# A change to a kernel

A Trainium2 kernel in raw Bass. Each change is traced through the code before it is run; then its result is given, and at the end why.

## The inputs

From the reference program:

~~~python
kernel_name = 'mk_gnn_preln_d1_gnn_r64_0878eb'
_drawn_inputs = setup_inputs
def setup_inputs(seed: int=0):
    np.random.seed(seed)
    _w = jnp.asarray
    def _rec_inputs():
        import jax
        import jax.numpy as jnp
        _gk = jax.random.key(seed)
        x = -0.000202 + 1 * jax.random.normal(jax.random.fold_in(_gk, 1), (100000, 64), jnp.float32)
        src = jax.random.randint(jax.random.fold_in(_gk, 2), (25000,), 0, 100000, jnp.int32)
        dst = jax.random.randint(jax.random.fold_in(_gk, 3), (25000,), 0, 100000, jnp.int32)
        _o = jnp.argsort(dst, stable=True)
        src = src[_o]
        dst = dst[_o]
        edge_attr_32 = 0.000189758 + 1.00013 * jax.random.normal(jax.random.fold_in(_gk, 11), (25000, 32), jnp.float32)
        return (x, src, dst, edge_attr_32)
    x, src, dst, edge_attr_32 = _rec_inputs()
    def _L0_gnn_setup():
        import jax, jax.numpy as jnp
        import numpy as np
        N_NODES = 100000
        N_EDGES = 25000
        NODE_F = 64
        EDGE_F = 32
        BN_EPS = 1e-05
        key = jax.random.key(seed)
        ks = jax.random.split(key, 8)
        in_dim = 2 * NODE_F + EDGE_F
        scale = 1.0 / np.sqrt(in_dim)
        return {'node_attrs': jax.random.normal(ks[0], (N_NODES, NODE_F), jnp.float32), 'edge_index': jax.random.randint(ks[1], (2, N_EDGES), 0, N_NODES, jnp.int64), 'edge_attrs': jax.random.normal(ks[2], (N_EDGES, EDGE_F), jnp.float32), 'W_f': jax.random.normal(ks[3], (in_dim, NODE_F), jnp.float32) * scale, 'b_f': jnp.zeros((NODE_F,), jnp.float32), 'W_s': jax.random.normal(ks[4], (in_dim, NODE_F), jnp.float32) * scale, 'b_s': jnp.zeros((NODE_F,), jnp.float32), 'gamma': jnp.ones((NODE_F,), jnp.float32), 'beta': jnp.zeros((NODE_F,), jnp.float32)}
    _L0_gnn_all = _L0_gnn_setup()
    _L0_gnn_in = {k: v for k, v in _L0_gnn_all.items() if k in ('W_f', 'b_f', 'W_s', 'b_s', 'gamma', 'beta')}
    del _L0_gnn_all
    return {'x': x, 'src': src, 'dst': dst, 'edge_attr_32': edge_attr_32, 'L0_gnn_W_f': _L0_gnn_in['W_f'], 'L0_gnn_b_f': _L0_gnn_in['b_f'], 'L0_gnn_W_s': _L0_gnn_in['W_s'], 'L0_gnn_b_s': _L0_gnn_in['b_s'], 'L0_gnn_gamma': _L0_gnn_in['gamma'], 'L0_gnn_beta': _L0_gnn_in['beta']}
def setup_inputs(seed=0):
    import zlib
    import numpy as np
    out = dict(_drawn_inputs(seed))
    spreads = {'L0_gnn_b_f': (0.0, 0.8),
     'L0_gnn_b_s': (0.0, 0.8),
     'L0_gnn_gamma': (1.0, 0.2),
     'L0_gnn_beta': (0.0, 0.1)}
    factors = {}
    for name, (base, spread) in spreads.items():
        noise = np.random.default_rng([zlib.crc32(name.encode()), seed]).standard_normal(out[name].shape)
        drawn = base * np.exp(spread * noise) if base else spread * noise
        out[name] = jnp.asarray(drawn.astype(out[name].dtype))
    for name, factor in factors.items():
        out[name] = (out[name] * factor).astype(out[name].dtype)
    return out
~~~

## The kernel

This version passes the check below. Parts that the changes do not touch are left out, as marked.

~~~python
from contextlib import ExitStack
import concourse.bass as bass
from concourse import mybir
F32 = mybir.dt.float32
BF16 = mybir.dt.bfloat16
I32 = mybir.dt.int32
ALU = mybir.AluOpType
ACT = mybir.ActivationFunctionType
AX = mybir.AxisListType
P = 128
# ... lines 11 to 17 stand in the diff
E_COLS = EDGES // P
E_REST = EDGES - P * E_COLS
ALL_TILES = E_COLS + 1
GROUPS = ALL_TILES // TILES
LAST = GROUPS - 1
N_ROWS = NODES // P
N_REST = NODES - P * N_ROWS
LAST_ROWS = N_ROWS - BULK * LAST
UNROLL = 6
ITERS = LAST // UNROLL
SKEW = UNROLL - 1
STEPS = GROUPS + SKEW
# ... lines 30 to 39 stand in the diff
K_BLK = 32
BLOCKS = [(r, min(S_BLK, SPILL * BULK - r)) for r in range(0, SPILL * BULK, S_BLK)]
SPILLED_BLOCKS = len(BLOCKS)
BLOCKS += [(r, min(K_BLK, N_ROWS - r)) for r in range(SPILL * BULK, N_ROWS, K_BLK)]
NB = len(BLOCKS)
M_BUFS = 9
SQ_ROWS = 16
SQ_BUFS = 3
Y_ROWS = 32
BANK_ROWS = 8
SPLIT = 3
class Group:
    def __init__(self, it, off):
        self.it, self.off = it, off
    def back(self, n):
        return Group(self.it, self.off - n)
    @property
    def known(self):
        return isinstance(self.it, int)
    @property
    def n(self):
        return self.it * UNROLL + self.off
    def slot(self, ring):
        return self.off % ring
    def uses(self, ring):
        return self.it * (UNROLL // ring) + self.off // ring
    def exists(self):
        return not self.known or 0 <= self.n < GROUPS
    def nodes(self):
        return not self.known or SKEW <= self.n < STEPS
    @property
    def first_row(self):
        return 0 if self.exists() else GATHERED
    @property
    def end_row(self):
        return ROWS if self.nodes() else GATHERED
def wait_group(eng, sem, g, per=1):
    if not g.known or g.n >= 0:
        eng.wait_ge(sem, per * (g.n + 1) if per > 1 else g.n + 1)
def in_steps(g):
    return not g.known or 0 <= g.n < STEPS
def run_groups(eng, step, extra):
    for u in range(UNROLL):
        step(Group(0, u))
    with eng.Fori(1, ITERS) as it:
        for u in range(UNROLL):
            step(Group(it, u))
    for u in range(GROUPS - LAST + extra):
        step(Group(ITERS, u))
def build(nc, x, src, dst, ea, w_f, b_f, w_s, b_s, gamma, beta, out, msgs, y_spill):
    x_rows = x[0:P * N_ROWS, :].rearrange("(p r) f -> p r f", p=P)
    ea_tiles = ea[0:P * E_COLS, :].rearrange("(p t) f -> p t f", p=P)
    m_rows = msgs[0:P * N_ROWS, :].rearrange("(p r) f -> p r f", p=P)
    out_rows = out[0:P * N_ROWS, :].rearrange("(p r) f -> p r f", p=P)
    with ExitStack() as outer:
        def sem(name):
            return outer.enter_context(nc.semaphore(name))
        def keep(name, shape, dt=F32):
            return outer.enter_context(nc.sbuf_tensor(name, shape, dt))
        y_kept = keep("y_kept", [P, KEPT_ROWS, F])
        ones = keep("ones", [P, P])
        ident = keep("ident", [P, P])
        eps_col = keep("eps_col", [P, 1])
        one_col = keep("one_col", [P, 1])
        msg_sum = keep("msg_sum", [P, F])
        stage_one(nc, sem, x, src, dst, ea, w_f, b_f, w_s, b_s, msgs, y_spill,
                  x_rows, ea_tiles, m_rows, y_kept, ones, ident, eps_col, one_col, msg_sum)
        stage_two(nc, sem, msgs, y_spill, gamma, beta, out, m_rows, out_rows,
                  y_kept, ones, ident, eps_col, msg_sum)
def stage_one(nc, sem, x, src, dst, ea, w_f, b_f, w_s, b_s, msgs, y_spill,
              x_rows, ea_tiles, m_rows, y_kept, ones, ident, eps_col, one_col, msg_sum):
    with ExitStack() as ctx:
        def sb(name, shape, dt=F32):
            return ctx.enter_context(nc.sbuf_tensor(name, shape, dt))
        def ps(name, shape):
            return ctx.enter_context(nc.psum_tensor(name, shape, F32))
        ids = sb("ids", [P, 2, ALL_TILES], I32)
        src_f = sb("src_f", [P, ALL_TILES])
# ... lines 118 to 124 stand in the diff
        b_row = sb("b_row", [1, TILES, 2 * F])
        own = sb("own", [P, UNROLL, TILES])
        gidx = sb("gidx", [P, UNROLL, 2, TILES], I32)
        xg = sb("xg", [P, SLOTS, ROWS, F])
        eas = sb("eas", [P, SLOTS, TILES, EF])
# ... lines 130 to 134 left out
        row_rstd = sb("row_rstd", [P, ROWS])
        z_t = sb("z_t", [P, TILES, P])
        ea_t = sb("ea_t", [P, P])
        spl = sb("spl", [P, TILES, 2 * F])
# ... lines 139 to 146 stand in the diff
        comb = sb("comb", [P, UNROLL, TILES, F])
        ps_z = ps("ps_z", [P, TILES, P])
        ps_e = ps("ps_e", [P, P])
# ... lines 150 to 156 stand in the diff
        w_cleared = sem("w_cleared")
        masks_set = sem("masks_set")
        masks_made = sem("masks_made")
        consts = sem("consts")
        prep = sem("prep")
        zeros_set = sem("zeros_set")
        table_zeroed = sem("table_zeroed")
        x_loaded = [sem(f"x_loaded{i}") for i in range(SLOTS)]
        ea_loaded = [sem(f"ea_loaded{i}") for i in range(SLOTS)]
        gathered = [sem(f"gathered{i}") for i in range(SLOTS)]
# ... lines 167 to 184 left out
        spl_done = sem("spl_done")
        soft_done = sem("soft_done")
        gate_done = sem("gate_done")
# ... lines 188 to 194 stand in the diff
        moved_done = sem("moved_done")
        target_done = sem("target_done")
        accumulated = sem("accumulated")
        slots_free = sem("slots_free")
# ... lines 199 to 203 left out
        def _(sp):
            for c, v in enumerate((src, dst)):
                sp.dma_start(ids[:, c, 0:E_COLS],
                             v[0:P * E_COLS].rearrange("(p t) -> p t", p=P)).then_inc(ids_loaded, 16)
                sp.dma_start(ids[0:E_REST, c, E_COLS:ALL_TILES],
                             v[P * E_COLS:EDGES].rearrange("(p t) -> p t", t=1)).then_inc(ids_loaded, 16)
                sp.dma_start(ids[E_REST:P, c, E_COLS:ALL_TILES],
                             v[0:P - E_REST].rearrange("(p t) -> p t", t=1)).then_inc(ids_loaded, 16)
            def load_nodes(g):
                slot = g.slot(SLOTS)
                wait_group(sp, y_done, g.back(SLOTS))
                if g.known and g.n == STEPS - 1:
                    sp.dma_start(xg[:, slot, GATHERED:GATHERED + LAST_ROWS, :],
                                 x_rows[:, BULK * LAST:N_ROWS, :]).then_inc(x_loaded[slot], 16)
                    sp.dma_start(xg[0:N_REST, slot, GATHERED + LAST_ROWS, :],
                                 x[P * N_ROWS:NODES, :]).then_inc(x_loaded[slot], 16)
                else:
                    sp.dma_start(xg[:, slot, GATHERED:ROWS, :],
                                 x_rows[:, bass.ds((g.n - SKEW) * BULK, BULK), :]).then_inc(x_loaded[slot], 16)
            def load_edges(g):
                slot = g.slot(SLOTS)
                wait_group(sp, ea_turned, g.back(SLOTS))
                if g.known and g.n == LAST:
                    sp.dma_start(eas[:, slot, 0:TILES - 1, :],
                                 ea_tiles[:, E_COLS - TILES + 1:E_COLS, :]).then_inc(ea_loaded[slot], 16)
                    sp.dma_start(eas[0:E_REST, slot, TILES - 1, :],
                                 ea[P * E_COLS:EDGES, :]).then_inc(ea_loaded[slot], 16)
                    sp.dma_start(eas[E_REST:P, slot, TILES - 1, :],
                                 ea[0:P - E_REST, :]).then_inc(ea_loaded[slot], 16)
# ... lines 233 to 235 left out
            def load(g):
                if g.nodes():
                    load_nodes(g)
                if g.exists():
                    load_edges(g)
# ... lines 241 to 295 stand in the diff
                step(Group(ITERS, u))
            pool.wait_ge(accumulated, 16 * ALL_TILES)
        @block.vector
        def _(dve):
            dve.memset(zeros[:, :], 0.0).then_inc(zeros_set, 1)
            dve.memset(w_e[:, :, :], 0.0).then_inc(w_cleared, 1)
            dve.wait_ge(ids_loaded, 96)
            dve.tensor_copy(gidx[:, 0, :, :], ids[:, :, 0:TILES]).then_inc(staged, 1)
            dve.memset(ones[:, :], 1.0)
# ... lines 305 to 316 stand in the diff
            dve.tensor_tensor(small[:, 3:4], src_f[:, E_COLS:ALL_TILES], small[:, 2:3],
                              ALU.subtract).then_inc(prep, 1)
            dve.wait_ge(prep, 3)
            dve.tensor_scalar(src_f[:, E_COLS:ALL_TILES], small[:, 3:4], small[:, 1:2], small[:, 2:3],
                              ALU.mult, ALU.add).then_inc(prep, 1)
            dve.wait_ge(prep, 4)
            dve.tensor_copy(own[:, 0, :], src_f[:, 0:TILES]).then_inc(own_staged, 1)
            def stage_indices(g):
                dve.tensor_copy(gidx[:, g.slot(UNROLL), :, :],
                                ids[:, :, bass.ds(g.n * TILES, TILES)]).then_inc(staged, 1)
                wait_group(dve, target_done, g.back(UNROLL))
                dve.tensor_copy(own[:, g.slot(UNROLL), :],
                                src_f[:, bass.ds(g.n * TILES, TILES)]).then_inc(own_staged, 1)
            def sums(g):
                slot, rows = g.slot(SLOTS), slice(g.first_row, g.end_row)
                if g.exists():
                    dve.wait_ge(gathered[slot], 16 * GATHERED * g.uses(SLOTS) + 16 * GATHERED)
                if g.nodes():
                    extra = 16 * (X_LAST - 1) if g.known and g.n == STEPS - 1 else 0
                    dve.wait_ge(x_loaded[slot], 16 * (g.uses(SLOTS) - len(range(slot, SKEW, SLOTS))) + 16 + extra)
                wait_group(dve, centred, g.back(1))
                dve.tensor_reduce(row_sum[:, rows], xg[:, slot, rows, :], AX.X, ALU.add).then_inc(summed, 1)
            def centre(g):
                wait_group(dve, summed, g)
                if g.back(2).exists():
                    wait_group(dve, z_turned, g.back(2))
                wait_group(dve, y_done, g.back(2))
                rows = slice(g.first_row, g.end_row)
                dve.scalar_tensor_tensor(
                    out=xc[:, g.slot(2), rows, :],
                    in0=row_sum[:, rows].unsqueeze(2).to_broadcast([P, g.end_row - g.first_row, F]),
                    scalar=-1.0 / F, in1=xg[:, g.slot(SLOTS), rows, :], op0=ALU.mult, op1=ALU.add,
                ).then_inc(centred, 1)
            def sum_squares(g):
                wait_group(dve, squared, g)
# ... lines 352 to 384 stand in the diff
                wait_group(dve, msg_done, g.back(1))
                wait_group(dve, gate_done, g.back(1))
                dve.scalar_tensor_tensor(out=soft[:, :, :], in0=ps_v[g.slot(2)][:, :, :], scalar=0.0, in1=spl[:, :, :],
                                         op0=ALU.max, op1=ALU.add).then_inc(soft_done, 1)
            def normalise(g):
                wait_group(dve, rstd_done, g)
                rows = slice(g.first_row, g.end_row)
                h = xc[:, g.slot(2), rows, :]
                dve.scalar_tensor_tensor(out=h, in0=h, scalar=0.0,
                                         in1=row_rstd[:, rows].unsqueeze(2)
                                         .to_broadcast([P, g.end_row - g.first_row, F]),
                                         op0=ALU.max, op1=ALU.mult).then_inc(h_done, 1)
            def residual(g, spill):
                if not g.nodes():
                    dve.sem_inc(y_done, 1)
# ... lines 400 to 404 left out
                dve.tensor_tensor(y_kept[:, bass.ds(row, BULK), :], xc[:, g.slot(2), GATHERED:ROWS, :],
                                  xg[:, g.slot(SLOTS), GATHERED:ROWS, :], ALU.add).then_inc(y_done, 1)
            def message(g):
                wait_group(dve, gate_done, g)
                wait_group(dve, comb_done, g.back(1))
                dve.tensor_tensor(msg[:, :, :], gate[:, :, :], soft[:, :, F:2 * F], ALU.mult).then_inc(msg_done, 1)
            def step(g, spill):
                if g.back(3).exists():
                    message(g.back(3))
                if g.back(-1).exists():
                    stage_indices(g.back(-1))
                if in_steps(g.back(1)):
                    sum_squares(g.back(1))
                if in_steps(g):
                    sums(g)
                    centre(g)
# ... lines 421 to 431 stand in the diff
            dve.tensor_scalar(w_e[:, :, 0:F], w_e[:, :, 0:F], -1.0, None, ALU.mult)
            dve.tensor_scalar(b_row[:, :, 0:F], b_row[:, :, 0:F], -1.0, None, ALU.mult).then_inc(prep, 1)
            for u in range(1, UNROLL):
                step(Group(0, u), True)
            first_kept = (SPILL + 1 + SKEW) // UNROLL
            with dve.Fori(1, first_kept) as it:
                for u in range(UNROLL):
                    step(Group(it, u), True)
            with dve.Fori(first_kept, ITERS) as it:
                for u in range(UNROLL):
                    step(Group(it, u), False)
            for u in range(STEPS - LAST + 1):
                step(Group(ITERS, u), False)
        @block.scalar
        def _(act):
            act.preload_act_table_set("natural_log_exp_and_others")
            act.wait_ge(zeros_set, 1)
            whole = N_ROWS // BULK * BULK
            def zero_table(u):
                n = whole // ZERO_PARTS
                act.dma_start(m_rows[:, u * n:(u + 1) * n, :].rearrange("p (n r) f -> p n (r f)", r=BULK),
                              zeros[:, :].unsqueeze(1).to_broadcast([P, n // BULK, BULK * F])
                              ).then_inc(table_zeroed, 16)
                if u == ZERO_PARTS - 1:
# ... lines 456 to 464 stand in the diff
                wait_group(act, ssq_done, g.back(1))
                rows = slice(g.first_row, g.end_row)
                act.activation(sq[:, rows, :], xc[:, g.slot(2), rows, :], ACT.Square).then_inc(squared, 1)
            def rstd(g):
                wait_group(act, ssq_done, g)
                wait_group(act, rstd_done, g.back(1))
                rows = slice(g.first_row, g.end_row)
                act.activation(row_lnv[:, rows], row_ssq[:, rows], ACT.Ln, bias=eps_col[:, 0:1],
                               scale=1.0 / F).then_inc(lnv_done, 1)
                wait_group(act, lnv_done, g)
                wait_group(act, h_done, g.back(1))
                act.activation(row_rstd[:, rows], row_lnv[:, rows], ACT.Exp, scale=-0.5).then_inc(rstd_done, 1)
            def gates(g):
                wait_group(act, soft_done, g)
                wait_group(act, msg_done, g.back(1))
                act.activation(gate[:, :, :], soft[:, :, 0:F], ACT.Exp, scale=-1.0).then_inc(gate_done, 1)
# ... lines 481 to 486 left out
            def softplus_log(g):
                wait_group(act, v_done, g)
                wait_group(act, soft_done, g.back(1))
                act.activation(spl[:, :, :], ps_v[g.slot(2)][:, :, :], ACT.Abs).then_inc(spl_steps, 1)
                act.wait_ge(spl_steps, 2 * g.n + 1)
# ... lines 492 to 500 stand in the diff
                row = (g.n - SKEW) * BULK
                act.dma_start(y_spill[:, bass.ds(row, BULK), :],
                              y_kept[:, bass.ds(row, BULK), :]).then_inc(spilled, 16)
            def step(g, spills):
                if in_steps(g.back(1)):
                    rstd(g.back(1))
                if g.back(2).exists():
                    softplus_log(g.back(2))
                if in_steps(g):
                    square(g)
                if g.back(1).exists():
                    copy_turned(g.back(1))
                if g.back(2).exists():
# ... lines 514 to 519 stand in the diff
                zero_table(u)
            act.wait_ge(w_cleared, 1)
            for c, (w, b) in enumerate(((w_f, b_f), (w_s, b_s))):
                cols = slice(c * F, (c + 1) * F)
                act.dma_start(w_z[0:F, cols], w[0:F, :]).then_inc(w_loaded, 16)
                act.dma_start(w_z[F:2 * F, cols], w[F:2 * F, :]).then_inc(w_loaded, 16)
                for j in range(TILES):
                    act.dma_start(w_e[j * EF:(j + 1) * EF, j, cols], w[2 * F:2 * F + EF, :]).then_inc(w_loaded, 16)
                    act.dma_start(b_row[0:1, j, cols], b.rearrange("(a f) -> a f", a=1)).then_inc(w_loaded, 16)
            for u in range(UNROLL):
                for k in range(ZERO_AHEAD + 2 * u, min(ZERO_AHEAD + 2 * u + 2, ZERO_PARTS)):
                    zero_table(k)
                step(Group(0, u), True)
            first_kept = (SPILL + 1 + SKEW) // UNROLL
            with act.Fori(1, first_kept) as it:
                for u in range(UNROLL):
                    step(Group(it, u), True)
            with act.Fori(first_kept, ITERS) as it:
                for u in range(UNROLL):
                    step(Group(it, u), False)
            for u in range(STEPS - LAST + 1):
                step(Group(ITERS, u), False)
# ... lines 542 to 544 left out
        def _(pe):
            pe.wait_ge(masks_made, 2)
            pe.wait_ge(consts, 1)
            pe.wait_ge(prep, 5)
            pe.matmul(ps_sum[:, :], zeros[:, 0:P], zeros[:, 0:F], start=True, stop=True,
                      skip_group_check=True).then_inc(sum_started, 1)
            def turn_edges(g):
                extra = 16 * (EA_LAST - 1) if g.known and g.n == LAST else 0
                pe.wait_ge(ea_loaded[g.slot(SLOTS)], 16 * g.uses(SLOTS) + 16 + extra)
                wait_group(pe, ea_copied, g.back(1))
                pe.transpose(ps_e[:, :], eas[:, g.slot(SLOTS), :, :].rearrange("p t f -> p (t f)"),
# ... lines 556 to 561 stand in the diff
                                    ident[:, :], start=True, stop=True)
                ins.then_inc(src_spread, 1)
            def turn_z(g):
                wait_group(pe, h_done, g)
                wait_group(pe, z_copied, g.back(1))
                for j in range(TILES):
                    ins = pe.transpose(ps_z[:, j, :],
                                       xc[:, g.slot(2), 2 * j:2 * j + 2, :].rearrange("p c f -> p (c f)"),
                                       ident[:, :])
                ins.then_inc(z_turned, 1)
            def products(g):
# ... lines 573 to 576 left out
                pe.matmul(v[:, :, :].rearrange("p t f -> p (t f)"), ones[0:1, :],
                          b_row[0:1, :, :].rearrange("p t f -> p (t f)"), start=True, stop=True)
                for j in range(TILES):
                    pe.matmul(v[:, j, :], ea_t[:, :], w_e[:, j, :], start=False, stop=True,
                              skip_group_check=True)
                    ins = pe.matmul(v[:, j, :], z_t[:, j, :], w_z[:, :], start=False, stop=True,
# ... lines 583 to 603 stand in the diff
                    ins = pe.matmul(ps_sum[:, :], w[:, :], msg[:, j, :], start=False, stop=True, skip_group_check=True)
                ins.then_inc(comb_done, 1)
            def step(g):
                if g.back(3).exists():
                    combine(g.back(3))
                if g.back(1).exists():
                    turn_edges(g.back(1))
                    turn_z(g.back(1))
                    products(g.back(1))
                    spread_sources(g.back(1))
            run_groups(pe, step, 3)
def stage_two(nc, sem, msgs, y_spill, gamma, beta, out, m_rows, out_rows, y_kept, ones, ident, eps_col, msg_sum):
    with ExitStack() as ctx:
        def sb(name, shape, dt=F32):
            return ctx.enter_context(nc.sbuf_tensor(name, shape, dt))
        m_buf = sb("m_buf", [P, M_BUFS, max(n for _, n in BLOCKS), F])
        m_rest = sb("m_rest", [N_REST, F])
# ... lines 621 to 626 left out
        var = sb("var", [P, F])
        lnv = sb("lnv", [P, F])
        scale = sb("scale", [P, F])
# ... lines 630 to 636 stand in the diff
        ps_tot = ps_all[:, SQ_BUFS * SQ_ROWS, :]
        ps_y = [ps_all[:, i * Y_ROWS:(i + 1) * Y_ROWS, :] for i in range(2)]
        m_loaded = [sem(f"m_loaded{i}") for i in range(M_BUFS)]
# ... lines 640 to 653 left out
        split_done = sem("split_done")
# ... lines 655 to 657 left out
        rest_done = sem("rest_done")
# ... lines 659 to 664 left out
        rest_row = (LAST - SPILL) * BULK + LAST_ROWS
# ... lines 666 to 673 left out
        def y_of(b):
            r0, n = BLOCKS[b]
            if b >= SPILLED_BLOCKS:
                return y_kept[:, r0 - SPILL * BULK:r0 - SPILL * BULK + n, :]
            return y_kept[:, b * S_BLK:b * S_BLK + n, :]
        takes = {}
        for b in range(SPILLED_BLOCKS):
            lo, hi = b * S_BLK, b * S_BLK + BLOCKS[b][1]
            over = [i for i, k in enumerate(order) if k >= SPILLED_BLOCKS
                    and BLOCKS[k][0] - SPILL * BULK < hi and BLOCKS[k][0] - SPILL * BULK + BLOCKS[k][1] > lo]
            takes[b] = max(over)
# ... lines 685 to 690 left out
        def _(sp):
# ... lines 692 to 695 left out
            sp.dma_start(m_rest[:, :], msgs[P * N_ROWS:NODES, :]).then_inc(rest_loaded, 16)
            sp.dma_start(gam[:, :], gamma.rearrange("(a f) -> a f", a=1).to_broadcast([P, F])).then_inc(affine_loaded, 16)
            sp.dma_start(bet[:, :], beta.rearrange("(a f) -> a f", a=1).to_broadcast([P, F])).then_inc(affine_loaded, 16)
            for i in range(M_BUFS, NB):
                b = order[i]
                r0, n = BLOCKS[b]
                if b < SPILLED_BLOCKS:
                    sp.wait_ge(y_summed, sums_of(takes[b]))
                    sp.dma_start(y_of(b), y_spill[:, r0:r0 + n, :]).then_inc(y_loaded[b], 16)
# ... lines 705 to 707 left out
        def _(act):
            for k, (b, r, n) in enumerate(parts):
# ... lines 710 to 713 left out
                ins = act.activation(ps_sq[k % SQ_BUFS][:, 0:n, :], m_buf[:, b % M_BUFS, r:r + n, :], ACT.Square)
                ins.then_inc(part_squared, 1)
                if r + n == BLOCKS[b][1]:
                    act.wait_ge(part_squared, k + 1)
                    act.sem_inc(block_squared, 1)
            act.wait_ge(rest_loaded, 16)
            act.wait_ge(part_added, len(parts) - SQ_BUFS + 1)
            act.activation(ps_sq[len(parts) % SQ_BUFS][0:N_REST, 0, :], m_rest[:, :], ACT.Square).then_inc(part_squared, 1)
            act.wait_ge(var_ready, 1)
            act.activation(lnv[:, :], var[:, :], ACT.Ln, bias=eps_col[:, 0:1]).then_inc(ln_ready, 1)
            act.wait_ge(ln_ready, 1)
            act.activation(var[:, :], lnv[:, :], ACT.Exp, scale=-0.5).then_inc(rstd_ready, 1)
# ... lines 726 to 729 left out
            act.wait_ge(rest_done, 3)
            act.dma_start(out[P * N_ROWS:NODES, :], m_rest[:, :]).then_inc(rest_stored, 16)
            for k in range(M_BUFS):
                last = max(i for i in range(NB) if buf_of(i) == k)
                act.wait_ge(stored[k], 16 * stores_of(last))
            act.wait_ge(rest_stored, 16)
        @block.tensor
# ... lines 737 to 743 stand in the diff
                    pe.wait_ge(y_loaded[b], 16)
                if k >= 2:
# ... lines 746 to 759 stand in the diff
                dve.wait_ge(part_squared, k + 1)
                if k:
                    dve.wait_ge(part_added, k)
                dve.tensor_tensor(sq_acc[:, 0:n, :], sq_acc[:, 0:n, :], ps_sq[k % SQ_BUFS][:, 0:n, :],
                                  ALU.add).then_inc(part_added, 1)
# ... lines 765 to 767 left out
            dve.tensor_tensor(sq_acc[0:N_REST, 0, :], sq_acc[0:N_REST, 0, :], ps_sq[k % SQ_BUFS][0:N_REST, 0, :],
                              ALU.add).then_inc(part_added, 1)
            dve.wait_ge(part_added, k + 1)
            dve.tensor_reduce(sq_row[:, :], sq_acc[:, :, :].rearrange("p r f -> p f r"), AX.X,
                              ALU.add).then_inc(acc_reduced, 1)
            dve.tensor_scalar(mean[:, :], msg_sum[:, :], 1.0 / NODES, None, ALU.mult).then_inc(chain, 1)
            dve.wait_ge(chain, 1)
            dve.tensor_tensor(mean2[:, :], mean[:, :], mean[:, :], ALU.mult).then_inc(chain, 1)
            dve.wait_ge(chain, 2)
            dve.wait_ge(total_ready, 1)
            dve.scalar_tensor_tensor(out=var[:, :], in0=ps_tot, scalar=1.0 / NODES, in1=mean2[:, :],
                                     op0=ALU.mult, op1=ALU.subtract).then_inc(var_ready, 1)
            dve.wait_ge(rstd_ready, 1)
            dve.wait_ge(affine_loaded, 32)
            dve.tensor_tensor(scale[:, :], var[:, :], gam[:, :], ALU.mult).then_inc(chain, 1)
            dve.wait_ge(chain, 3)
            dve.tensor_tensor(mean2[:, :], mean[:, :], scale[:, :], ALU.mult).then_inc(chain, 1)
# ... lines 785 to 791 stand in the diff
                if k < SPLIT - 1:
# ... lines 793 to 814 stand in the diff
                m = m_buf[:, buf_of(i), 0:n, :]
                dve.wait_ge(m_loaded[buf_of(i)], 16 * loads_of(i))
                dve.tensor_tensor(m, m, scale[:, :].unsqueeze(1).to_broadcast([P, n, F]), ALU.mult).then_inc(scaled, 1)
                dve.wait_ge(scaled, i + 1)
                while k < len(y_parts) and y_parts[k][0] == i:
                    _, r, w = y_parts[k]
                    dve.wait_ge(y_summed, k + 1)
# ... lines 822 to 827 stand in the diff
    import numpy as _np
    import concourse.bacc as _bacc
    from concourse.bass_utils import run_bass_kernel_spmd as _run
# ... lines 831 to 836 left out
    out = nc.dram_tensor("out_dram", (NODES, F), F32, kind="ExternalOutput").ap()
    msgs = nc.dram_tensor("msgs_dram", (NODES + DUMP, F), F32, kind="Internal").ap()
    y_spill = nc.dram_tensor("y_spill_dram", (P, SPILL * BULK, F), F32, kind="Internal").ap()
    build(nc, *args, out, msgs, y_spill)
    r = _run(nc, [arrays], core_ids=[0])
    return r.results[0]["out_dram"]
~~~

## The check

Each version is built for the chip and then run in the instruction-level simulator with its race detector on. The run must end, and the outputs must be finite and agree with the reference within bounds. A version can fail by a data race, a semaphore race, a deadlock, NaN or inf, wrong values, a read of memory that it has not written, or a refusal by the build. The simulator fills memory that was never written with NaN and refuses most reads of bytes that still belong to an earlier tile.

## Change 1, to the kernel above

~~~diff
--- before.py
+++ after.py
@@ -11,7 +11,6 @@
 NODES, EDGES, F, EF = 100000, 25000, 64, 32
 EPS = 1e-5
 TILES = 4
-PAIRS = TILES // 2
 GATHERED = 2 * TILES
 BULK = 16
 ROWS = GATHERED + BULK
@@ -30,10 +29,10 @@
 SLOTS = 3
 SPILL = 18
 KEPT_ROWS = (GROUPS - SPILL) * BULK
-ACC_LAG = 5
+ACC_LAG = 8
 ZERO_PARTS = 12
 ZERO_AHEAD = 3
-DUMP = 3 * P
+DUMP = (TILES + 1) * P
 assert ALL_TILES == TILES * GROUPS and ITERS * UNROLL == LAST and UNROLL % SLOTS == 0
 assert 0 < LAST_ROWS < BULK
 S_BLK = 32
@@ -118,7 +117,7 @@
         dump_row = sb("dump_row", [P, TILES])
         small = sb("small", [P, 4])
         real = sb("real", [P, P])
-        earlier = sb("earlier", [P, P])
+        upto = sb("upto", [P, P])
         zeros = sb("zeros", [P, BULK * F])
         w_z = sb("w_z", [P, 2 * F])
         w_e = sb("w_e", [P, TILES, 2 * F])
@@ -139,8 +138,11 @@
         soft = sb("soft", [P, TILES, 2 * F])
         gate = sb("gate", [P, TILES, F])
         msg = sb("msg", [P, TILES, F])
-        same = sb("same", [P, PAIRS, 2, 2 * P])
-        before = sb("before", [P, PAIRS, 2, P])
+        same = sb("same", [P, TILES, TILES, P])
+        not_later = sb("not_later", [P, TILES, P])
+        matches = sb("matches", [P, TILES])
+        no_later = sb("no_later", [P, TILES])
+        later = sb("later", [P, TILES])
         gap = sb("gap", [P, TILES])
         moved = sb("moved", [P, TILES])
         target = sb("target", [P, UNROLL, TILES], I32)
@@ -150,7 +152,6 @@
         ps_v = [ps(f"ps_v{i}", [P, TILES, 2 * F]) for i in range(2)]
         ps_src = ps("ps_src", [P, TILES, P])
         ps_c = ps("ps_c", [P, TILES, F])
-        ps_n = ps("ps_n", [P, TILES])
         ps_sum = ps("ps_sum", [P, F])
         ids_loaded = sem("ids_loaded")
         w_loaded = sem("w_loaded")
@@ -188,7 +189,9 @@
         msg_done = sem("msg_done")
         src_spread = sem("src_spread")
         same_done = sem("same_done")
-        before_done = sem("before_done")
+        same_steps = sem("same_steps")
+        not_later_done = sem("not_later_done")
+        later_done = sem("later_done")
         comb_done = sem("comb_done")
         comb_copied = sem("comb_copied")
         gap_done = sem("gap_done")
@@ -241,55 +244,45 @@
             run_groups(sp, load, SKEW)
         @block.gpsimd
         def _(pool):
-            pool.sem_inc(slots_free, PAIRS * UNROLL - 1)
+            pool.sem_inc(slots_free, UNROLL - 1)
             pool.memset(ident[:, :], 0.0).then_inc(masks_set, 1)
-            pool.memset(earlier[:, :], 1.0).then_inc(masks_set, 1)
+            pool.memset(upto[:, :], 1.0).then_inc(masks_set, 1)
             pool.wait_ge(masks_set, 2)
             pool.affine_select(out=ident[:, :], in_=ident[:, :], compare_op=ALU.not_equal, fill=1.0,
                                base=0, pattern=[[-1, P]], channel_multiplier=1).then_inc(masks_made, 1)
-            pool.affine_select(out=earlier[:, :], in_=earlier[:, :], compare_op=ALU.is_gt, fill=0.0,
-                               base=0, pattern=[[1, P]], channel_multiplier=-1).then_inc(masks_made, 1)
-            def gather(g, q):
-                s = g.slot(SLOTS)
-                for j in (2 * q, 2 * q + 1):
+            pool.affine_select(out=upto[:, :], in_=upto[:, :], compare_op=ALU.is_ge, fill=0.0,
+                               base=0, pattern=[[-1, P]], channel_multiplier=1).then_inc(masks_made, 1)
+            def gather(g):
+                slot = g.slot(SLOTS)
+                for j in range(TILES):
                     for c in range(2):
                         pool.indirect_dma_start(
-                            xg[:, s, 2 * j + c, :], None, x,
+                            xg[:, slot, 2 * j + c, :], None, x,
                             bass.IndirectOffsetOnAxis(ap=gidx[:, g.slot(UNROLL), c, j:j + 1], axis=0),
-                        ).then_inc(gathered[s], 16)
-            def accumulate(g, q):
-                if g.known:
-                    pairs = g.n * PAIRS + q
-                    if pairs:
-                        pool.wait_ge(accumulated, 32 * pairs)
-                else:
-                    pool.wait_ge(accumulated, 32 * PAIRS * g.n + 32 * q)
+                        ).then_inc(gathered[slot], 16)
+            def accumulate(g):
+                wait_group(pool, comb_copied, g)
+                wait_group(pool, target_done, g)
+                wait_group(pool, accumulated, g.back(1), 16 * TILES)
                 pool.sem_inc(slots_free, 1)
-                for j in (2 * q, 2 * q + 1):
+                for j in range(TILES):
                     pool.indirect_dma_start(
                         msgs, bass.IndirectOffsetOnAxis(ap=target[:, g.slot(UNROLL), j:j + 1], axis=0),
                         comb[:, g.slot(UNROLL), j, :], None, compute_op=ALU.add,
                     ).then_inc(accumulated, 16)
             def step(g):
-                old = g.back(ACC_LAG)
-                if g.known and g.n == ACC_LAG:
-                    pool.wait_ge(table_zeroed, 16 * (ZERO_PARTS + 2))
                 if not g.known or g.n < GROUPS:
                     wait_group(pool, staged, g)
                     wait_group(pool, centred, g.back(SLOTS))
                     pool.sem_inc(gathers_begun, 1)
-                    gather(g, 0)
-                if old.exists():
-                    wait_group(pool, comb_copied, old)
-                    wait_group(pool, target_done, old)
-                    accumulate(old, 0)
-                if not g.known or g.n < GROUPS:
-                    gather(g, 1)
-                if old.exists():
-                    accumulate(old, 1)
-            for u in range(UNROLL):
-                step(Group(0, u))
-            with pool.Fori(1, ITERS) as it:
+                    gather(g)
+                if g.known and g.n == ACC_LAG:
+                    pool.wait_ge(table_zeroed, 16 * (ZERO_PARTS + 2))
+                if g.back(ACC_LAG).exists():
+                    accumulate(g.back(ACC_LAG))
+            for u in range(2 * UNROLL):
+                step(Group(u // UNROLL, u % UNROLL))
+            with pool.Fori(2, ITERS) as it:
                 for u in range(UNROLL):
                     step(Group(it, u))
             for u in range(1 + ACC_LAG):
@@ -305,12 +298,12 @@
             dve.memset(one_col[:, :], 1.0)
             dve.memset(eps_col[:, :], EPS).then_inc(consts, 1)
             dve.wait_ge(masks_made, 2)
-            dve.tensor_reduce(small[:, 0:1], earlier[:, :], AX.X, ALU.add).then_inc(prep, 1)
+            dve.tensor_reduce(small[:, 0:1], upto[:, :], AX.X, ALU.add).then_inc(prep, 1)
             dve.wait_ge(prep, 1)
             for j in range(TILES):
-                dve.tensor_scalar(dump_row[:, j:j + 1], small[:, 0:1], float(NODES + P * (j % 2)), None, ALU.add)
-            dve.tensor_scalar(small[:, 1:2], small[:, 0:1], float(P - 1 - E_REST) + 0.5, None, ALU.is_gt)
-            dve.tensor_scalar(small[:, 2:3], small[:, 0:1], float(NODES + 2 * P), None, ALU.add)
+                dve.tensor_scalar(dump_row[:, j:j + 1], small[:, 0:1], float(NODES + P * j - 1), None, ALU.add)
+            dve.tensor_scalar(small[:, 1:2], small[:, 0:1], float(E_REST) + 0.5, None, ALU.is_lt)
+            dve.tensor_scalar(small[:, 2:3], small[:, 0:1], float(NODES + TILES * P - 1), None, ALU.add)
             dve.tensor_copy(src_f[:, :], ids[:, 0, :]).then_inc(prep, 1)
             dve.wait_ge(prep, 2)
             dve.tensor_scalar(real[:, :], ones[:, :], small[:, 1:2], None, ALU.mult)
@@ -352,33 +345,28 @@
                 wait_group(dve, lnv_done, g.back(1))
                 rows = slice(g.first_row, g.end_row)
                 dve.tensor_reduce(row_ssq[:, rows], sq[:, rows, :], AX.X, ALU.add).then_inc(ssq_done, 1)
-            def same_source(g):
+            def count_not_later(g):
                 wait_group(dve, src_spread, g)
-                wait_group(dve, comb_done, g.back(1))
-                cols = own[:, g.slot(UNROLL), :].rearrange("p (q b) -> p q b", q=PAIRS)
-                for q in range(PAIRS):
-                    ins = dve.tensor_tensor(
-                        same[:, q, :, :],
-                        ps_src[:, 2 * q:2 * q + 2, :].rearrange("p a i -> p (a i)").unsqueeze(1)
-                        .to_broadcast([P, 2, 2 * P]),
-                        cols[:, q, :].unsqueeze(2).to_broadcast([P, 2, 2 * P]), ALU.is_equal)
-                ins.then_inc(same_done, 1)
+                wait_group(dve, later_done, g.back(1))
+                for b in range(TILES):
+                    ins = dve.scalar_tensor_tensor(
+                        out=not_later[:, b, :], in0=ps_src[:, b, :], scalar=own[:, g.slot(UNROLL), b:b + 1],
+                        in1=upto[:, :], op0=ALU.is_equal, op1=ALU.mult, accum_out=no_later[:, b:b + 1])
+                ins.then_inc(not_later_done, 1)
+            def targets(g):
+                rows = own[:, g.slot(UNROLL), :]
                 wait_group(dve, same_done, g)
-                for a in range(2):
-                    ins = dve.tensor_tensor(before[:, :, a, :], same[:, :, a, a * P:(a + 1) * P],
-                                            earlier[:, :].unsqueeze(1).to_broadcast([P, PAIRS, P]), ALU.mult)
-                ins.then_inc(before_done, 1)
-            def targets(g):
-                wait_group(dve, comb_done, g)
-                rows = own[:, g.slot(UNROLL), :]
+                wait_group(dve, not_later_done, g)
+                dve.tensor_tensor(later[:, :], matches[:, :], no_later[:, :], ALU.subtract).then_inc(later_done, 1)
                 wait_group(dve, moved_done, g.back(1))
                 dve.tensor_tensor(gap[:, :], dump_row[:, :], rows, ALU.subtract).then_inc(gap_done, 1)
+                wait_group(dve, later_done, g)
                 wait_group(dve, gap_done, g)
                 wait_group(dve, target_done, g.back(1))
-                dve.scalar_tensor_tensor(out=moved[:, :], in0=ps_n[:, :], scalar=0.0, in1=gap[:, :],
+                dve.scalar_tensor_tensor(out=moved[:, :], in0=later[:, :], scalar=0.5, in1=gap[:, :],
                                          op0=ALU.is_gt, op1=ALU.mult).then_inc(moved_done, 1)
                 wait_group(dve, moved_done, g)
-                wait_group(dve, slots_free, g, PAIRS)
+                wait_group(dve, slots_free, g)
                 dve.tensor_tensor(target[:, g.slot(UNROLL), :], moved[:, :], rows, ALU.add).then_inc(target_done, 1)
             def softplus(g):
                 wait_group(dve, spl_done, g)
@@ -421,11 +409,11 @@
                 if in_steps(g.back(1)):
                     normalise(g.back(1))
                     residual(g.back(1), spill)
-                if g.back(2).exists():
-                    same_source(g.back(2))
-                    softplus(g.back(2))
                 if g.back(3).exists():
                     targets(g.back(3))
+                if g.back(2).exists():
+                    count_not_later(g.back(2))
+                    softplus(g.back(2))
             step(Group(0, 0), True)
             dve.wait_ge(w_loaded, 16 * (4 + 2 * TILES + 2 * TILES))
             dve.tensor_scalar(w_z[:, 0:F], w_z[:, 0:F], -1.0, None, ALU.mult)
@@ -456,9 +444,9 @@
                     act.dma_start(m_rows[:, whole:N_ROWS, :],
                                   zeros[:, 0:(N_ROWS - whole) * F].rearrange("p (r f) -> p r f", f=F)
                                   ).then_inc(table_zeroed, 16)
-                    over = (N_REST + DUMP) // 32
-                    act.dma_start(msgs[P * N_ROWS:NODES + DUMP, :].rearrange("(p r) f -> p (r f)", p=32),
-                                  zeros[0:32, 0:over * F]).then_inc(table_zeroed, 16)
+                    over = (N_REST + DUMP) // 96
+                    act.dma_start(msgs[P * N_ROWS:NODES + DUMP, :].rearrange("(p r) f -> p (r f)", p=96),
+                                  zeros[0:96, 0:over * F]).then_inc(table_zeroed, 16)
             act.wait_ge(consts, 1)
             def square(g):
                 wait_group(act, centred, g)
@@ -492,9 +480,22 @@
                 act.activation(spl[:, :, :], spl[:, :, :], ACT.Exp, scale=-1.0).then_inc(spl_steps, 1)
                 act.wait_ge(spl_steps, 2 * g.n + 2)
                 act.activation(spl[:, :, :], spl[:, :, :], ACT.Ln, bias=one_col[:, 0:1]).then_inc(spl_done, 1)
+            def same_source(g):
+                wait_group(act, src_spread, g)
+                wait_group(act, comb_done, g.back(1))
+                for b in range(TILES):
+                    ins = act.activation(same[:, b, b:TILES, :], ps_src[:, b:TILES, :], ACT.Abs, scale=-1.0,
+                                         bias=own[:, g.slot(UNROLL), b:b + 1])
+                ins.then_inc(same_steps, 1)
+                wait_group(act, same_steps, g)
+                wait_group(act, later_done, g.back(1))
+                for b in range(TILES):
+                    ins = act.activation(same[:, b, b:TILES, :], same[:, b, b:TILES, :], ACT.Relu, scale=-1.0,
+                                         bias=one_col[:, 0:1], accum_out=matches[:, b:b + 1])
+                ins.then_inc(same_done, 1)
             def copy_comb(g):
                 wait_group(act, comb_done, g)
-                wait_group(act, slots_free, g, PAIRS)
+                wait_group(act, slots_free, g)
                 act.activation(comb[:, g.slot(UNROLL), :, :], ps_c[:, :, :], ACT.Copy).then_inc(comb_copied, 1)
             def spill(g):
                 wait_group(act, y_done, g)
@@ -514,6 +515,8 @@
                     gates(g.back(2))
                 if g.back(3).exists():
                     copy_comb(g.back(3))
+                if g.back(2).exists():
+                    same_source(g.back(2))
                 if spills and g.back(1).nodes():
                     spill(g.back(1))
             for u in range(ZERO_AHEAD):
@@ -556,6 +559,7 @@
                              ident[:, :]).then_inc(ea_turned, 1)
             def spread_sources(g):
                 wait_group(pe, same_done, g.back(1))
+                wait_group(pe, not_later_done, g.back(1))
                 wait_group(pe, own_staged, g)
                 for j in range(TILES):
                     ins = pe.matmul(ps_src[:, j, :], own[:, g.slot(UNROLL), j:j + 1].to_broadcast([P, P]),
@@ -583,21 +587,12 @@
                                     skip_group_check=True)
                 ins.then_inc(v_done, 1)
             def combine(g):
-                wait_group(pe, before_done, g)
+                wait_group(pe, same_done, g)
                 wait_group(pe, msg_done, g)
                 wait_group(pe, comb_copied, g.back(1))
-                wait_group(pe, moved_done, g.back(1))
-                for q in range(PAIRS):
-                    for a in range(2):
-                        j = 2 * q + a
-                        for b in range(2):
-                            pe.matmul(ps_c[:, j, :], same[:, q, b, a * P:(a + 1) * P], msg[:, 2 * q + b, :],
-                                      start=(b == 0), stop=(b == 1))
-                        if a == 1:
-                            pe.matmul(ps_n[:, j:j + 1], same[:, q, 0, P:2 * P], ones[:, 0:1],
-                                      start=True, stop=False)
-                        pe.matmul(ps_n[:, j:j + 1], before[:, q, a, :], ones[:, 0:1],
-                                  start=(a == 0), stop=True)
+                for j in range(TILES):
+                    for b in range(j + 1):
+                        pe.matmul(ps_c[:, j, :], same[:, b, j, :], msg[:, b, :], start=(b == 0), stop=(b == j))
                 last = g.known and g.n == LAST
                 for j in range(TILES):
                     w = real if last and j == TILES - 1 else ones
@@ -630,7 +625,7 @@
         shift = sb("shift", [P, F])
         part = sb("part", [P, SPLIT, F], BF16)
         left = sb("left", [P, SPLIT, F])
-        shift_rows = sb("shift_rows", [P, BANK_ROWS, F], BF16)
+        shift_row = sb("shift_row", [P, F], BF16)
         ones_b = sb("ones_b", [SPLIT, P], BF16)
         ps_all = ctx.enter_context(nc.psum_tensor("ps_all", [P, 2 * Y_ROWS, F], F32))
         ps_sq = [ps_all[:, i * SQ_ROWS:(i + 1) * SQ_ROWS, :] for i in range(SQ_BUFS)]
@@ -737,7 +732,7 @@
         def _(pe):
             pe.wait_ge(acc_reduced, 1)
             pe.matmul(ps_tot, ones[:, :], sq_row[:, :], start=True, stop=True).then_inc(total_ready, 1)
-            pe.wait_ge(split_done, SPLIT + 1)
+            pe.wait_ge(split_done, SPLIT)
             for k, (i, r, n) in enumerate(y_parts):
                 b = order[i]
                 if b < SPILLED_BLOCKS:
@@ -746,14 +741,15 @@
                     pe.wait_ge(added, k - 1)
                 for c in range(0, n, BANK_ROWS):
                     w = min(BANK_ROWS, n - c)
-                    to = ps_y[k % 2][:, c:c + w, :].rearrange("p r f -> p (r f)")
-                    pe.matmul(to, ident[:, :], y_of(b)[:, r + c:r + c + w, :].rearrange("p r f -> p (r f)"),
+                    to = ps_y[k % 2][:, c:c + w, :]
+                    pe.matmul(to, ident[:, :], y_of(b)[:, r + c:r + c + w, :],
                               start=True, stop=False)
-                    ins = pe.matmul(to, ones_b[:, :], shift_rows[0:SPLIT, 0:w, :].rearrange("p r f -> p (r f)"),
+                    ins = pe.matmul(to, ones_b[:, :], shift_row[0:SPLIT, :].unsqueeze(1).to_broadcast([SPLIT, w, F]),
                                     start=False, stop=True)
                 ins.then_inc(y_summed, 1)
         @block.vector
         def _(dve):
+            dve.memset(ones_b[:, :], 1.0)
             dve.memset(sq_acc[:, :, :], 0.0).then_inc(part_cleared, 1)
             dve.wait_ge(part_cleared, 1)
             for k, (b, r, n) in enumerate(parts):
@@ -785,7 +781,6 @@
             dve.wait_ge(chain, 4)
             dve.tensor_tensor(shift[:, :], bet[:, :], mean2[:, :], ALU.subtract).then_inc(shift_ready, 1)
             dve.wait_ge(shift_ready, 1)
-            dve.memset(ones_b[:, :], 1.0)
             for k in range(SPLIT):
                 dve.tensor_copy(part[:, k, :], shift[:, :] if k == 0 else left[:, k, :]).then_inc(chain, 1)
                 dve.wait_ge(chain, 5 + 2 * k)
@@ -793,22 +788,14 @@
                     dve.tensor_tensor(left[:, k + 1, :], shift[:, :] if k == 0 else left[:, k, :], part[:, k, :],
                                       ALU.subtract).then_inc(chain, 1)
                     dve.wait_ge(chain, 6 + 2 * k)
-            rows = shift_rows[:, :, :]
             for k in range(SPLIT):
-                own_part = part[:, k, :].unsqueeze(1).to_broadcast([P, BANK_ROWS, F])
                 if k == 0:
-                    ins = dve.tensor_scalar(rows, own_part, ident[:, k:k + 1], None, ALU.mult)
+                    ins = dve.tensor_scalar(shift_row[:, :], part[:, k, :], ident[:, k:k + 1], None, ALU.mult)
                 else:
-                    ins = dve.scalar_tensor_tensor(out=rows, in0=own_part, scalar=ident[:, k:k + 1], in1=rows,
-                                                   op0=ALU.mult, op1=ALU.add)
+                    ins = dve.scalar_tensor_tensor(out=shift_row[:, :], in0=part[:, k, :], scalar=ident[:, k:k + 1],
+                                                   in1=shift_row[:, :], op0=ALU.mult, op1=ALU.add)
                 ins.then_inc(split_done, 1)
                 dve.wait_ge(split_done, k + 1)
-            dve.sem_inc(split_done, 1)
-            dve.tensor_tensor(m_rest[:, :], m_rest[:, :], scale[0:N_REST, :], ALU.mult).then_inc(rest_done, 1)
-            dve.wait_ge(rest_done, 1)
-            dve.tensor_tensor(m_rest[:, :], m_rest[:, :], y_kept[0:N_REST, rest_row, :], ALU.add).then_inc(rest_done, 1)
-            dve.wait_ge(rest_done, 2)
-            dve.tensor_tensor(m_rest[:, :], m_rest[:, :], shift[0:N_REST, :], ALU.add).then_inc(rest_done, 1)
             k = 0
             for i, b in enumerate(order):
                 n = BLOCKS[b][1]
@@ -822,6 +809,11 @@
                     dve.tensor_tensor(m[:, r:r + w, :], m[:, r:r + w, :], ps_y[k % 2][:, 0:w, :],
                                       ALU.add).then_inc(added, 1)
                     k += 1
+            dve.tensor_tensor(m_rest[:, :], m_rest[:, :], scale[0:N_REST, :], ALU.mult).then_inc(rest_done, 1)
+            dve.wait_ge(rest_done, 1)
+            dve.tensor_tensor(m_rest[:, :], m_rest[:, :], y_kept[0:N_REST, rest_row, :], ALU.add).then_inc(rest_done, 1)
+            dve.wait_ge(rest_done, 2)
+            dve.tensor_tensor(m_rest[:, :], m_rest[:, :], shift[0:N_REST, :], ALU.add).then_inc(rest_done, 1)
 _INS = ["x", "src", "dst", "edge_attr_32", "L0_gnn_W_f", "L0_gnn_b_f", "L0_gnn_W_s", "L0_gnn_b_s",
         "L0_gnn_gamma", "L0_gnn_beta"]
 def kernel(**inputs):
~~~

### Trace

1. Hunks in order.
   - `PAIRS` goes; `ACC_LAG` 5→8; `DUMP` 384→640 rows.
   - `earlier`→`upto`. `same` becomes [P,4,4,128]; `not_later`, `matches`, `no_later`, `later` replace `before`; PSUM `ps_n` goes.
   - Semaphores `same_steps`, `not_later_done`, `later_done` replace `before_done`.
   - Pool: initial `slots_free`, masks, whole-group gather and accumulate, two peeled trips.
   - DVE: constants, `count_not_later`, `targets`, step order.
   - ACT: dump-row zeroing over 96 partitions, new `same_source`.
   - PE: `spread_sources` wait, `combine`.
   - Stage two: `shift_row` broadcast, `split_done` count, `ones_b` memset earlier, `m_rest` work later.

2. Constants. E_COLS=195, E_REST=40, ALL_TILES=196, GROUPS=49, LAST=48, ITERS=8, SKEW=5, STEPS=54, N_ROWS=781, N_REST=32. The zero tail covers 32+640=672 rows = 96·7; 7·64=448 columns fit in `zeros` (1024). `table_zeroed` still ends at 14 DMAs, matching `16 * (ZERO_PARTS + 2)`.

3. Mask arithmetic. `upto` keeps 1 where p−i≥0, so its row sum is p+1. `dump_row` = NODES+128j−1+p+1 = NODES+128j+p. Real rows: p+1<40.5, so p≤39, which is 40 edges. Fake edges get NODES+512+p, at most NODES+639, inside `DUMP`. All are below 2^24 and exact in fp32.

4. Is every target unique over four tiles, now that four accumulating DMAs fly together? The Trainium skill warns that a write landing inside another accumulate of the same bytes is lost. `same[b,j]` is relu(1−|src_j−own_b|), exactly 0 or 1. `matches[b]` counts equal sources in tiles b..3; `no_later[b]` counts those in tile b with i≤p, itself included. The difference is the number of later occurrences. A row with any goes to its own dump row. The kept row is the last one. `combine` sums `same[:, b, j, :]` over b=0..j and over every p of tile j, so the kept row holds the whole sum. Unwritten blocks of `same` (j<b) are never read. Groups are serialised by `wait_group(pool, accumulated, g.back(1), 16 * TILES)`, i.e. 64·n. Values hold.

5. `slots_free` starts at 5 and gains one when accumulate(a) begins, after group a−1 has landed. Its value is then a+6, which admits writers up to n=a+5, whose slot belonged to a−1. That guards both `comb` and `target`.

6. Does lag 8 deadlock on six slots? At step s, DVE `targets(s-3)` and ACT `copy_comb(s-3)` need `slots_free` ≥ s−2, so accumulate(s−8), which Pool issues at its step s. At s=8: group 5 needs 6; Pool step 8 needs staged(8) from DVE step 7, centred(5) from DVE step 5, the zeroing, and comb/target of group 0 from step 3. None needs DVE or ACT step 8. In a middle trip s=20, accumulate(12) needs group 12, finished at step 15, and accumulated(11). At the end Pool runs n=48..56, so accumulate(48) comes at 56. The peel covers n=0..11 with known numbers, so the n=8 wait is emitted, and the loop starts at 12 with back(8)=4. No cycle.

7. Cycle among PE, ACT and DVE. At step g+2, DVE runs message(g−1), …, `targets(g-1)`, `count_not_later(g)`, `softplus(g)`. `targets(g-1)` needs same_done(g−1) from ACT step g+1. `count_not_later(g)` needs src_spread(g) from PE step g+1, which needs same_done(g−1) and not_later_done(g−1), both of step g+1. ACT `same_source(g)` needs comb_done(g−1): PE step g+2 begins with that combine, fed by same_done(g−1), message(g−1) and comb_copied(g−2). Its second half needs later_done(g−1), which DVE reaches without `same_source(g)`. Closed. Final trips: PE reaches 51 for combine(48); DVE and ACT reach 54.

8. Two engines now read `ps_src`: DVE in `count_not_later`, ACT in the Abs pass. The Trainium skill's PSUM page counts read against read on one bank and quadrant as a collision. Are they ordered? ACT's step calls `gates(g.back(2))` before `same_source(g.back(2))`, and `gates` does `wait_group(act, soft_done, g)`. `softplus(g)` follows `count_not_later(g)` on DVE, and VectorE's queue is strict FIFO. So ACT's read starts after DVE's read of the same group. The next overwrite waits both `same_done` and `not_later_done` of g−1.

9. Small buffers. `matches`: ACT rewrites after later_done(g−1), behind its only reader. `no_later` and `not_later`: the same wait on DVE. `later` is rewritten before the moved_done(g−1) wait printed in `targets(g)`; is the read of g−1 done? `targets(g-1)` already waited `moved_done` for its own group, so yes. `later` is read only after `wait_group(dve, later_done, g)`. `same` Abs to Relu in place: `same_steps` waits. `same` against the PE read: comb_done(g−1). `own` slot refill waits target_done(g−6), behind same_done and not_later_done; ACT's first read of `own` is ordered through own_staged→PE→src_spread. The removed moved_done wait in `combine` guarded only `ps_n`.

10. Legality and space. `scalar_tensor_tensor` has one PSUM tensor and `upto` in SBUF; ACT reads PSUM, writes SBUF, with [P,1] bias. Abs and Relu are cheap fillers of the preloaded table set. `combine` flags: start at b=0, stop at b=j, with the j groups in turn, so none is open when another starts. SBUF: `same` adds 4 KiB; adding printed tensors and likely sizes for the left-out ones gives about 200 KiB against 208, with the sizes on hidden lines not certain.

11. Stage two. `shift_row` row k holds part k through the `ident` column; its in-place updates are separated by `split_done` waits, and the third increment is the last write, so PE's wait for 3 suffices. `ones_b` is set earlier on the same in-order engine. The moving operand has a zero step in its middle dim, 3 partitions and at most 512 columns. Moved `m_rest`: `rest_row` = 30·16+13 = 493, above the reloaded rows 0..287, so late reading sees kept data. ACT waits `rest_done` 3 after hidden lines; the DVE loop never waits on the rest store in printed lines.

12. No fault follows from the printed lines. The riskiest new access is ACT's read of `ps_src` beside DVE's; `wait_group(act, soft_done, g)` in `gates` orders them. Left open are the accumulator outputs' builder handling and the hidden sizes. The forecast is a pass.

Verdict before the run: it passes the check (chance of passing: 84 in 100).

### Result

The version passed the check.

## Why change 1 passed

A near version deadlocked:

~~~text
DeadlockException: Deadlock detected!
simulate(): machine quiescent with 9 timeline(s) still parked — deadlock:
  Core 0: DVE waits for an instruction of its own.
  The program has branches, so an instruction said to be still to come may never run.
  Core 0: DVE is stuck at I-1174 (TensorScalarPtr, kernel.py:352): later_done (Sem144) is 0 and must be >= 1. DVE I-1184 (TensorTensor, kernel.py:360) would add 1, but comes 7 instructions after this wait, on the same engine; 18 more instructions would add to it.
[cut]
~~~

From that version to this one:

~~~diff
--- before.py
+++ after.py
@@ -410,9 +410,9 @@
                     normalise(g.back(1))
                     residual(g.back(1), spill)
+                if g.back(3).exists():
+                    targets(g.back(3))
                 if g.back(2).exists():
                     count_not_later(g.back(2))
                     softplus(g.back(2))
-                if g.back(3).exists():
-                    targets(g.back(3))
             step(Group(0, 0), True)
             dve.wait_ge(w_loaded, 16 * (4 + 2 * TILES + 2 * TILES))
~~~

The easiest place to break is the self-wait on VectorE. `count_not_later(g)` does `wait_group(dve, later_done, g.back(1))`, because its `accum_out` rewrites `no_later`, which `targets` of the preceding group reads. The only increment of `later_done` is in `targets`, on the same engine. In one DVE step the two calls are `targets(g.back(3))` and `count_not_later(g.back(2))`, so the increment needed belongs to the same step.

The passing order issues `targets(g.back(3))` first. In the near version it came last. At step 2 group 0 has no predecessor, so no wait is emitted. At step 3 group 1 needs `later_done` ≥ 1, while `targets(0)` stood behind it. The message says exactly this: `later_done` is 0, must be ≥ 1, and I-1184 on the same engine would add 1 but comes after I-1174. The rule, an in-order engine cannot pass its own wait, is shown by the message and agrees with the Trainium skill's strict FIFO for VectorE.

The new order adds no cycle: `targets(g-1)` needs `same_done` of g−1, which ACT gives one step earlier, and `slots_free` ≥ g, which `accumulate(g-6)` supplies.

On a chip. No chip run of this version is shown, and a pass in the simulator leaves that open.

The trace in hindsight. The forecast was right. Step 7 decided it: it lists `targets(g-1)` ahead of `count_not_later(g)` and follows same_done and later_done across ACT, PE and DVE; step 9 names the `later_done` wait that guards `no_later`. The near run confirms that this order is what matters.

One phrase in step 4 is false: "over every p of tile j". In `same[:, b, j, :]` the contracted partition p belongs to tile b; j gives the output rows. The conclusion about the whole sum stands.

Step 10's "about 200 KiB" rested on left-out sizes, and step 11's store order partly on left-out lines. The pass settles both doubts left open in step 12, space and the accumulator outputs, for the build and the simulator only.

To carry over. When a function gains a wait on a semaphore that another function on the same in-order engine increments, run the first step in which the wait is emitted and check that the incrementing call is issued before it.
